# A change to a kernel

A Trainium2 kernel in raw Bass. Each change is traced through the code before it is run; then its result is given, and at the end why.

## The inputs

The reference program's inputs, by name, type and shape:

~~~text
L0_attn_x: float32 [2, 2048, 512]
L0_attn_in_proj_w: float32 [2048, 512]
L0_attn_conv_w: float32 [1024, 4]
L0_attn_conv_b: float32 [1024]
L0_attn_x_proj_w: float32 [1296, 1024]
L0_attn_dt_proj_w: float32 [16, 16]
L0_attn_dt_proj_b: float32 [16]
L0_attn_A_log: float32 [16]
L0_attn_D: float32 [16]
L0_attn_out_proj_w: float32 [512, 1024]
L0_ffn_w1: float32 [1408, 512]
L0_ffn_w2: float32 [1408, 512]
L0_ffn_w3: float32 [512, 1408]
~~~

## The kernel

This version passes the check below. Parts that the changes do not touch are left out, as marked.

~~~python
# ... lines 1 to 3 stand in the diff
from concourse import mybir
ACT = mybir.ActivationFunctionType
ALU = mybir.AluOpType
F32 = mybir.dt.float32
F16 = mybir.dt.float16
FP8 = mybir.dt.float8e4
P = 128
DMA = 16
XN_SCALE = 2.0 ** 5
W_SCALE = 2.0 ** 8
CONV_SCALE = 2.0 ** 7
S_SCALE = 2.0 * CONV_SCALE
Y_SCALE = 2.0 ** 10
XDT_SCALE = 2.0 ** 10
M_SCALE = 2.0 ** 6
# ... lines 19 to 25 stand in the diff
             "diag_mm": 16, "st_mm": 8, "y_turned": 8, "out_mm": 4, "up_mm": 22, "down_mm": 4,
             "hid_read": 8}
ACT_EVENTS = {"xt_hi": 4, "raw": 8, "acc": 8, "tap": 8, "silu_tanh": 8, "s_hi": 8, "z_tanh": 8,
              "bt": 1, "du": 1, "ct": 1, "xst_hi": 8, "st_hi": 8, "cst": 1, "ecs_dec": 2, "dst": 1, "btok": 1, "xs": 8, "xdt_hi": 8,
              "relu": 16, "exp": 16, "m_hi": 16, "yt_hi": 8, "up_tanh": 11, "hid_hi": 11}
DVE_EVENTS = {"stats": 4, "aggr": 4, "var_eps": 1, "rstd": 1, "xn": 4, "xt_lo": 4, "conv": 16,
              "silu": 8, "s_lo": 8, "gate": 8, "dt_step": 19, "cs_rest": 2, "bt_lo": 1, "ct_lo": 1, "xst_lo": 8, "st_lo": 8, "gt": 1,
              "xdt": 8, "xdt_lo": 8, "m_mult": 16, "m_lo": 16, "yoff": 8, "y_added": 8, "state": 8,
              "y_gated": 8, "yt_lo": 8, "attn": 4, "hid_f": 11, "hid_lo": 11, "out_ready": 4}
POOL_EVENTS = {"rstd_pow": 1, "halo_in": 8, "halo_out": 8, "convadd": 8, "skip": 8, "xe": 8,
# ... lines 36 to 47 stand in the diff
def mamba_ffn_block(nc, x, w_in, conv_w, conv_b, w_x, w_xdt, w_dt, dt_bias, a_log, d_skip, w_out,
                    w_ffn, ident, upper, out):
    batches, seqlen, dm = x.shape
# ... lines 51 to 53 left out
    ns = (w_x.shape[1] - di) // 2
    fh = (w_ffn.shape[1]) // (3 * dm) * P
    tb = 512
    nb = batches * seqlen // tb
    span = tb // batches
    chunks = tb // P
    kd, ki, kf = dm // P, di // P, fh // P
    taps = conv_w.shape[2]
    halo = taps - 1
    half = 512
    halves = di // half
# ... lines 65 to 68 left out
    assert batches == 2 and ns == P and chunks == 4 and dm == half and heads == 16
    assert kd == 4 and ki == 8 and kf == 11 and halo == 3
    pieces_per = kd * fh // half
# ... lines 72 to 84 stand in the diff
        D = {n: ctx.enter_context(nc.semaphore(n)) for n in
             ("ident_in", "taps_in", "small_in",
# ... lines 87 to 100 stand in the diff
        upp = sb("upp", [P, P])
        ones = sb("ones", [P, P])
# ... lines 103 to 114 left out
        banks = [ctx.enter_context(nc.psum_tensor(f"bank{n}", [P, half], F32)) for n in range(8)]
# ... lines 116 to 119 left out
        raw = [sb(f"raw{n}", [P, batches, halo + span]) for n in range(2)]
        tnh = [sb(f"tnh{n}", [P, tb]) for n in range(2)]
        full = [sb(f"full{n}", [P, tb]) for n in range(2)]
# ... lines 123 to 128 left out
        hid = arena[:].rearrange("p (k q t) -> p k q t", k=kf, q=2)
# ... lines 130 to 136 stand in the diff
        gt = sb("gt", [P, chunks, P])
        sml = {n: sb(n, [P, chunks, heads]) for n in
# ... lines 139 to 141 left out
        sums = nc.dram_tensor("sums", [chunks, heads, P], F32, kind="Internal").ap()
        csl = [sb(f"csl{g}", [P, hpg * P]) for g in range(2)]
        xs = [sb(f"xs{n}", [P, half]) for n in range(2)]
# ... lines 145 to 151 left out
        edc = [sb(f"edc{n}", [P, hpg * P]) for n in range(2)]
        mdc = [sb(f"mdc{n}", [P, 2, hpg * P], F16) for n in range(4)]
        branch = [t[:] for t in (*edc, *xs)]
        branch += [t[:].rearrange("p q t -> p (q t)").bitcast(F32) for t in mdc]
        yt = [sb(f"yt_{p}", [P, ki, P], F16) for p in ("hi", "lo")]
# ... lines 157 to 172 stand in the diff
            return t[:, h0:h0 + n].unsqueeze(2).to_broadcast([P, n, wide])
# ... lines 174 to 180 left out
        def slot(ring, n):
            return n % ring, (n // ring + 1) * DMA
        def c_bank(b):
# ... lines 184 to 191 stand in the diff
                    if c < 2:
                        sp.wait_ge(S["y_turned"], at(b - 1, "y_turned", 6 + c))
                    else:
# ... lines 195 to 244 stand in the diff
            def sums_out(b):
# ... lines 246 to 249 left out
                sp.dma_start(sums.rearrange("c h l -> h c l"),
                             cst[:].rearrange("h (c l) -> h c l", c=chunks)).then_inc(D["sums_out"], DMA)
# ... lines 252 to 263 left out
            def store(b, c):
                sp.wait_ge(S["out_ready"], at(b, "out_ready", c))
                sp.dma_start(rows(out, c, b), res[c][:]).then_inc(D[f"stored{c}"], DMA)
# ... lines 267 to 269 left out
            for dst, src in ((cw, conv_w), (cb, conv_b), (wdt, w_dt)):
                sp.dma_start(dst[:], src).then_inc(D["taps_in"], DMA)
# ... lines 272 to 275 left out
            for n in range(halves):
                sp.dma_start(full[n][0:heads, :], w_xdt[:, n * half:(n + 1) * half]).then_inc(
                    D["small_in"], DMA)
            sp.dma_start(upp[:], upper).then_inc(D["small_in"], DMA)
            for dst, src in ((dtb, dt_bias), (na, a_log), (dsk, d_skip)):
                sp.dma_start(dst[:], src.unsqueeze(0).to_broadcast([P, heads])).then_inc(
                    D["small_in"], DMA)
            sp.dma_start(bc_stage, w_x[:, bc].rearrange("(k p) n -> p k n", p=P)).then_inc(D["bc_in"], DMA)
            for n in range(halves * ki):
# ... lines 285 to 288 left out
                sp.dma_start(wx_stage[n], w_x[k * P:(k + 1) * P, hf * half:(hf + 1) * half]).then_inc(
                    D[f"wx_in{n % 8}"], DMA)
            for b in range(nb):
                cuts = prep_cuts()
                def aside():
# ... lines 294 to 301 stand in the diff
                    if u + 1 < len(units):
                        sums_in(b, u + 1)
                    for _ in range(4):
                        aside()
# ... lines 306 to 312 stand in the diff
                    if 1 <= m <= 4 and b < nb - 1:
                        load_x(b + 1, m - 1)
                for c in range(chunks):
                    store(b, c)
            for c in range(chunks):
                sp.wait_ge(D[f"stored{c}"], nb * DMA)
        def tensor_program(pe):
# ... lines 320 to 510 left out
            def ffn_up(b, m):
                for j in range(2):
                    if m >= 2 and j == 0:
                        pe.wait_ge(S["up_tanh"], at(b, "up_tanh", m - 2))
# ... lines 515 to 530 stand in the diff
                for m in range(kf):
                    for c in together:
# ... lines 533 to 535 left out
                        elif m == 0 and c == 1:
# ... lines 537 to 542 stand in the diff
                        if m == kf - 1:
                            i.then_inc(S["down_mm"], 1)
                        elif c == chunks - 1 and m < PER["hid_read"]:
# ... lines 546 to 548 left out
            for m in range(ki):
                x_branch(0, m)
                if m == 2:
# ... lines 552 to 557 left out
                    i.then_inc(S["w2_mm"], 1)
            pe.wait_ge(S["cleared"], 8)
            pe.wait_ge(S["ident_half"], 1)
            pe.wait_ge(S["z_lo"], kd)
            for b in range(nb):
# ... lines 563 to 581 stand in the diff
                    project(b, banks[3], di).then_inc(S["b_mm"], 1)
                    running_sums(b)
                    pe.wait_ge(S["acc"], at(b, "acc", 4))
                    project(b, c_bank(b), di + ns).then_inc(S["c_mm"], 1)
                turn_b(b)
                project_x(b, 0, lambda: gram(b))
                for u in range(len(units)):
# ... lines 589 to 601 left out
                    if u == 2 and b == 0:
                        pe.wait_ge(S["wout_lo"], ki)
                    if u and u % 2 == 0:
# ... lines 605 to 624 stand in the diff
                for together in ((0,), (1,), (2, 3)):
                    ffn_down(b, together, between)
        def scalar_program(act):
# ... lines 628 to 633 left out
            def x_branch(b, m):
                bk, r, tp = banks[4 + m % 4], raw[m % 2], (xdt, xst)[m % 2]
                act.wait_ge(S["branch_mm"], at(b, "branch_mm", m))
                if m >= 2:
# ... lines 638 to 643 stand in the diff
                    if m < 2:
                        act.wait_ge(S["m_lo"], at(b - 1, "m_lo", 14 + m))
                    elif m < 4:
                        act.wait_ge(S["y_skip"], at(b - 1, "y_skip", 4 + m))
                    else:
                        act.wait_ge(S["diag_mm"], at(b - 1, "diag_mm", 8 + m))
                act.activation(branch[m], bk[:], ACT.Identity, scale=cws[:, m:m + 1],
                               bias=cb[:, m:m + 1]).then_inc(S["acc"], 1)
                act.wait_ge(S["halo_in"], at(b, "halo_in", m))
                act.wait_ge(S["raw"], at(b, "raw", m))
# ... lines 654 to 662 left out
            def silu(b, m):
                act.wait_ge(S["conv"], at(b, "conv", 2 * m + 1))
# ... lines 665 to 668 left out
                act.activation(tnh[m % 2][:], branch[m], ACT.Tanh,
                               scale=0.5 / CONV_SCALE).then_inc(S["silu_tanh"], 1)
            def s_hi(b, m):
                act.wait_ge(S["silu"], at(b, "silu", m))
                if b == 0:
                    act.wait_ge(S["win_lo"], kd)
# ... lines 675 to 677 left out
            def win_hi(k):
                act.wait_ge(D[f"win_in{k}"], DMA)
                act.activation(win[0][:, k, 0:di], win_stage[k], ACT.Copy, scale=W_SCALE).then_inc(
                    S["win_hi"], 1)
            def z_hi(k):
                act.wait_ge(D[f"z_in{k}"], DMA)
                act.activation(win[0][:, k, di:2 * di], z_stage[k], ACT.Copy, scale=W_SCALE).then_inc(
                    S["z_hi"], 1)
            def wx_hi(n):
                hf, k = divmod(n, ki)
                act.wait_ge(D[f"wx_in{n % 8}"], (n // 8 + 1) * DMA)
                act.activation(wx[0][:, k, hf * half:(hf + 1) * half], wx_stage[n], ACT.Copy,
                               scale=W_SCALE).then_inc(S["wx_hi"], 1)
# ... lines 691 to 695 left out
            def project_z(b, u):
# ... lines 697 to 701 left out
                act.activation(tnh[u % 2][:], banks[1][:], ACT.Tanh,
                               scale=0.5 / (XN_SCALE * W_SCALE)).then_inc(S["z_tanh"], 1)
# ... lines 704 to 729 left out
            def decay(b, u):
                c, hf = units[u]
                for g in range(2):
# ... lines 733 to 735 left out
                    if u:
                        act.wait_ge(S["m_lo"], at(b, "m_lo", 2 * (u - 1) + g))
                    elif g:
                        act.wait_ge(S["s_lo"], at(b, "s_lo", 1))
                    for j in range(hpg):
                        h, cols = hf * hph + g * hpg + j, slice(j * P, (j + 1) * P)
                        i = act.activation(edc[g][:, cols], csl[g][:, cols], ACT.Relu, scale=-1.0,
                                           bias=sml["csv"][:, c, h:h + 1])
                    i.then_inc(S["relu"], 1)
                for g in range(2):
                    act.wait_ge(S["relu"], at(b, "relu", 2 * u + g))
                    act.activation(edc[g][:], edc[g][:], ACT.Exp, scale=-1.0).then_inc(S["exp"], 1)
                for g in range(2):
# ... lines 749 to 753 left out
                    act.mul(mdc[2 * (u % 2) + g][:, 0, :], edc[g][:], M_SCALE / B_SCALE ** 2).then_inc(S["m_hi"], 1)
            def turn_y(b, u):
# ... lines 756 to 760 left out
                elif u < halves and b == 0:
                    act.wait_ge(S["wx_lo"], ki)
# ... lines 763 to 765 left out
            def hid_hi(b, m):
# ... lines 767 to 771 left out
                act.copy(hid[:, m, 0, :], full[m % 2][:]).then_inc(S["hid_hi"], 1)
            def ffn_up(b, m):
# ... lines 774 to 776 left out
                else:
# ... lines 778 to 807 stand in the diff
            turned(0, (2, 3))
# ... lines 809 to 813 left out
            act.copy(idh[:], idn[:]).then_inc(S["ident_half"], 1)
            act.wait_ge(D["taps_in"], 3 * DMA)
            act.wait_ge(S["taps_scaled"], 3)
            for m in range(ki + 2):
# ... lines 818 to 828 left out
                if m == 2:
                    act.wait_ge(S["w2_mm"], 1)
                    act.activation(w2[:, :, 0, :], banks[1][:, 0:ki * heads].rearrange("p (k h) -> p k h", h=heads), ACT.Copy,
                                   scale=W_SCALE).then_inc(S["w2_hi"], 1)
                    act.wait_ge(D["small_in"], 6 * DMA)
                    act.activation(na[:], na[:], ACT.Exp).then_inc(S["na_exp"], 1)
                if m >= 2:
# ... lines 836 to 856 stand in the diff
                act.wait_ge(S["cst_mm"], at(b, "cst_mm", 0))
                if b:
                    act.wait_ge(D["sums_out"], b * DMA)
                act.copy(cst[:], banks[6][0:heads, :]).then_inc(S["cst"], 1)
# ... lines 861 to 867 stand in the diff
                act.copy(arena[:, after_s + 4 * tb:after_s + 6 * tb], banks[2][:].bitcast(F16)).then_inc(
# ... lines 869 to 891 left out
                for m in range(kf):
# ... lines 893 to 899 stand in the diff
                if b < nb - 1:
                    turned(b + 1)
                hid_hi(b, kf - 1)
# ... lines 903 to 912 left out
        def vector_program(dve):
# ... lines 914 to 918 left out
            def root(b):
                dve.wait_ge(S["aggr"], at(b, "aggr", 3))
                dve.tensor_scalar(rstd[:], mv[:, :, 1], 1e-5, None, ALU.add).then_inc(S["var_eps"], 1)
                if b == 0:
                    scale_taps()
                dve.wait_ge(S["rstd_pow"], at(b, "rstd_pow", 0))
                dve.tensor_scalar(rstd[:], rstd[:], XN_SCALE, None, ALU.mult).then_inc(S["rstd"], 1)
            def normalise(b, c):
                dve.wait_ge(S["rstd"], at(b, "rstd", 0))
                dve.tensor_scalar(xin[c][:], xin[c][:], mv[:, c, 0:1], rstd[:, c:c + 1],
                                  ALU.subtract, ALU.mult).then_inc(S["xn"], 1)
            def norm_step(b, n):
                if n < chunks:
                    statistics(b, n)
                elif n == chunks:
                    root(b)
                else:
                    normalise(b, n - chunks - 1)
            def turned(b, ks=range(kd)):
                for k in ks:
                    dve.wait_ge(S["xt_hi"], at(b, "xt_hi", k))
                    dve.tensor_tensor(xt[1][:, k, :], banks[4 + k][:], xt[0][:, k, :],
                                      ALU.subtract).then_inc(S["xt_lo"], 1)
# ... lines 942 to 973 left out
            def wx_lo(n):
# ... lines 975 to 1070 left out
            def decay(b, u):
# ... lines 1072 to 1079 left out
                for g in range(2):
                    md = mdc[2 * (u % 2) + g]
                    dve.wait_ge(S["m_hi"], at(b, "m_hi", 2 * u + g))
                    dve.scalar_tensor_tensor(out=md[:, 1, :], in0=edc[g][:], scalar=M_SCALE / B_SCALE ** 2,
                                             in1=md[:, 0, :], op0=ALU.mult,
                                             op1=ALU.subtract).then_inc(S["m_lo"], 1)
# ... lines 1086 to 1098 left out
            def scan(b, u):
                y_ = yac[u % 2]
                dve.wait_ge(S["y_skip"], at(b, "y_skip", u))
                dve.wait_ge(S["diag_mm"], at(b, "diag_mm", 2 * u + 1))
                dve.scalar_tensor_tensor(out=y_[:], in0=banks[4][:], scalar=1.0 / (M_SCALE * XDT_SCALE),
                                         in1=y_[:], op0=ALU.mult, op1=ALU.add).then_inc(S["y_added"], 1)
                dve.wait_ge(S["y_added"], at(b, "y_added", u))
                dve.tensor_tensor(y_[:], y_[:], gate[u % 2][:], ALU.mult).then_inc(S["y_gated"], 1)
            def turn_y(b, u):
# ... lines 1108 to 1110 left out
                dve.scalar_tensor_tensor(
                    out=yt[1][:, ks, :], in0=banks[7][:].rearrange("p (k t) -> p k t", k=per),
                    scalar=down, in1=yt[0][:, ks, :], op0=ALU.mult,
                    op1=ALU.subtract).then_inc(S["yt_lo"], 1)
            def project_out(b, j):
# ... lines 1116 to 1118 left out
                dve.scalar_tensor_tensor(out=res[c][:], in0=banks[7][:],
                                         scalar=1.0 / (Y_SCALE * W_SCALE), in1=res[c][:],
                                         op0=ALU.mult, op1=ALU.add).then_inc(S["attn"], 1)
            def ffn_up(b, m):
# ... lines 1123 to 1129 stand in the diff
            def hid_lo(b, m):
                dve.wait_ge(S["hid_hi"], at(b, "hid_hi", m))
                dve.tensor_tensor(hid[:, m, 1, :], full[m % 2][:], hid[:, m, 0, :],
                                  ALU.subtract).then_inc(S["hid_lo"], 1)
            def ffn_down(b, c):
                dve.wait_ge(S["down_mm"], at(b, "down_mm", c))
                dve.scalar_tensor_tensor(out=res[c][:], in0=banks[c][:], scalar=1.0 / HID_SCALE,
                                         in1=res[c][:], op0=ALU.mult, op1=ALU.add).then_inc(
# ... lines 1138 to 1176 stand in the diff
            turned(0, (2, 3))
# ... lines 1178 to 1182 left out
            for m in range(ki + 2):
# ... lines 1184 to 1191 left out
                if m == 2:
                    dve.wait_ge(S["w2_hi"], 1)
                    dve.scalar_tensor_tensor(out=w2[:, :, 1, :],
                                             in0=banks[1][:, 0:ki * heads].rearrange("p (k h) -> p k h", h=heads),
                                             scalar=W_SCALE, in1=w2[:, :, 0, :], op0=ALU.mult,
                                             op1=ALU.subtract).then_inc(S["w2_lo"], 1)
                    dve.wait_ge(S["na_exp"], 1)
                    dve.tensor_scalar(na[:], na[:], -1.0, None, ALU.mult).then_inc(S["na_neg"], 1)
# ... lines 1200 to 1202 left out
            dve.wait_ge(S["na_neg"], 1)
            for b in range(nb):
                cuts = prep_cuts()
                before = [("end", 0)]
                def aside():
                    if b == 0:
                        for kind, n in next(cuts):
                            prep_first(kind, n)
                            prep_second(*before[0])
                            before[0] = (kind, n)
# ... lines 1213 to 1225 stand in the diff
                dve.tensor_copy(v["csv"], banks[5][:, 0:w]).then_inc(S["cs_rest"], 1)
# ... lines 1227 to 1233 stand in the diff
                        wx_lo(n)
# ... lines 1235 to 1241 left out
                for u in range(len(units)):
# ... lines 1243 to 1258 left out
                    aside()
                    if u and u % 2 == 0:
                        project_out(b, u // 2 - 1)
# ... lines 1262 to 1272 stand in the diff
                    if m == 1:
# ... lines 1274 to 1279 stand in the diff
                def next_branch(m):
                    if b < nb - 1:
# ... lines 1282 to 1296 left out
        def gpsimd_program(pool):
            def root(b):
                pool.wait_ge(S["var_eps"], at(b, "var_eps", 0))
                if b == 0:
                    pool.wait_ge(S["half_set"], 1)
                pool.tensor_tensor(rstd[:], rstd[:], mhalf[:], ALU.pow).then_inc(S["rstd_pow"], 1)
            def x_branch(b, m):
                r, tp = raw[m % 2], (xdt, xst)[m % 2]
                if m >= 2:
                    pool.wait_ge(S["conv"], at(b, "conv", 2 * (m - 2) + 1))
                elif b:
# ... lines 1308 to 1313 stand in the diff
                pool.tensor_copy(hal[:, m, :, :], r[:, :, span:span + halo]).then_inc(S["halo_out"], 1)
                pool.wait_ge(S["acc"], at(b, "acc", m))
                pool.wait_ge(S["tap"], at(b, "tap", m))
                pool.tensor_tensor(branch[m], branch[m], tp[:], ALU.add).then_inc(S["convadd"], 1)
# ... lines 1318 to 1339 left out
            def scan(b, u):
                pool.wait_ge(S["yoff"], at(b, "yoff", u))
# ... lines 1342 to 1347 stand in the diff
                for part in state_parts[b]:
                    pool.memset(part[:], 0.0).then_inc(S["cleared"], 1)
            pool.memset(hal[:], 0.0).then_inc(S["cleared"], 1)
            pool.memset(ones[:], 1.0).then_inc(S["cleared"], 1)
            root(0)
            for m in range(ki):
# ... lines 1354 to 1367 stand in the diff
        block.tensor(tensor_program)
# ... lines 1369 to 1372 left out
def kernel(**inputs):
    import concourse.bacc as bacc
    from concourse.bass_utils import run_bass_kernel_spmd
    def get(name):
        return np.asarray(inputs[name])
# ... lines 1378 to 1383 stand in the diff
    cw = get("L0_attn_conv_w")
    ki = cw.shape[0] // P
    s_, l_ = np.arange(P)[:, None], np.arange(P)[None, :]
    upper = (s_ <= l_).astype(np.float32)
    arrays = {
# ... lines 1389 to 1393 left out
        "w_xdt": np.ascontiguousarray(w_x[di:di + heads]),
        "w_dt": np.ascontiguousarray(get("L0_attn_dt_proj_w").T),
        "dt_bias": get("L0_attn_dt_proj_b"),
# ... lines 1397 to 1403 stand in the diff
    nc = bacc.Bacc("TRN2", target_bir_lowering=False, num_devices=1, dynamic_dma_scratch_size=1024)
    args = [nc.dram_tensor(n, a.shape, mybir.dt.from_np(a.dtype), kind="ExternalInput").ap()
# ... lines 1406 to 1409 left out
~~~

## The check

Each version is built for the chip and then run in the instruction-level simulator with its race detector on. The run must end, and the outputs must be finite and agree with the reference within bounds. A version can fail by a data race, a semaphore race, a deadlock, NaN or inf, wrong values, a read of memory that it has not written, or a refusal by the build. The simulator fills memory that was never written with NaN and refuses most reads of bytes that still belong to an earlier tile.

## Change 1, to the kernel above

~~~diff
--- before.py
+++ after.py
@@ -1,3 +1,4 @@
+from collections import Counter
 from contextlib import ExitStack
 import numpy as np
 import concourse.bass as bass
@@ -19,7 +20,6 @@
 B_SCALE = 2.0 ** 6
 ST_SCALE = 2.0 ** 10
 XE_SCALE = 2.0 ** 10
-ROUND = 1.5 * 2.0 ** 23
 HID_SCALE = 2.0 * XN_SCALE
 PE_EVENTS = {"x_turned": 4, "branch_mm": 8, "z_mm": 8, "b_mm": 1, "dt_mm": 1, "c_mm": 1, "cs_mm": 1,
              "cst_mm": 1, "b_turned": 1, "g_mm": 1, "x_mm": 8, "off_mm": 8,
@@ -36,12 +36,10 @@
                "sd": 8, "y_skip": 8}
 ONCE = ("half_set", "cleared", "win_hi", "win_lo", "z_hi", "z_lo", "bc_hi", "bc_lo", "wx_hi", "wx_lo",
         "taps_scaled", "w2_mm", "w2_hi", "w2_lo",
-        "na_exp", "na_neg", "mag", "ident_half", "wout_hi", "wout_lo", "mag_sum", "mag_all", "gam", "rgam",
-        "tern_a", "tern_b", "tern_q")
+        "na_exp", "na_neg", "mag", "ident_half", "wout_hi", "wout_lo", "mag_sum", "mag_all", "gam", "bounds",
+        "below", "tern_q")
 PER = {**PE_EVENTS, **ACT_EVENTS, **DVE_EVENTS, **POOL_EVENTS}
-BESIDE_PROJ = [0, 0, 0]
-BESIDE_UNIT = [[3, 3, 3, 3], [3, 3, 3, 3], [3, 3, 3, 3], [2, 2, 2, 1],
-               [2, 1, 2, 1], [2, 1, 2, 1], [2, 1, 2, 1], [2, 2, 2, 1]]
+BESIDE_UNIT = [[2, 2, 2, 2]] * 7 + [[2, 1, 1, 2]]
 FOLLOWING = {(0, 5): 0, (0, 7): 1, (0, 9): 2, (1, 0): 3, (1, 2): 4, (1, 4): 5, (1, 6): 6, (1, 8): 7}
 def at(block, name, n):
     return block * PER[name] + n + 1
@@ -72,13 +70,19 @@
     n_ff = 3 * pieces_per
     beside_ffn = kf - 2
     units = [(c, hf) for c in (0, 2, 1, 3) for hf in range(halves)]
-    prep = [("mag", n) for n in range(12)] + [("wout", k) for k in range(ki)]
-    prep += [("mag", n) for n in range(12, n_ff)] + [("sums", 0), ("scales", 0)]
-    prep += [("tern", n) for n in range(n_ff - beside_ffn)] + [("end", 0)]
-    prep += [("tern", n) for n in range(n_ff - beside_ffn, n_ff)] + [("end", 0)]
-    assert sum(BESIDE_PROJ) + sum(map(sum, BESIDE_UNIT)) + kf - 1 == len(prep)
-    early = [p for p in prep if p[0] in ("mag", "wout")]
-    last_mag = [early.index(("mag", n)) for n in range(n_ff)]
+    def kinds(text):
+        count = Counter()
+        for kind in text.split():
+            kind = {"M": "mag", "O": "wout", "S": "sums", "B": "scales", "T": "tern"}[kind]
+            yield kind, count[kind]
+            count[kind] += 1
+    prep = list(kinds("M M M M M M M M  M M M O S O O O  O O O O M B M M  T M T M T M M M  T M T M T M T S "
+                      "M T M B T M M T  M T M T M M M M  M T S T B T " + "T T " * beside_ffn))
+    assert Counter(kind for kind, _ in prep) == {"mag": n_ff, "wout": ki, "sums": 3, "scales": 3, "tern": n_ff}
+    in_units = sum(map(sum, BESIDE_UNIT))
+    assert in_units + 2 * beside_ffn == len(prep)
+    loaded = [p for p in prep[:in_units] if p[0] in ("mag", "wout", "tern")]
+    n_early = sum(kind == "tern" for kind, _ in loaded)
     ctx = ExitStack()
     with ctx:
         S = {n: ctx.enter_context(nc.semaphore(n)) for n in (*PER, *ONCE)}
@@ -87,14 +91,14 @@
               *(f"x_in{n}" for n in range(4)), *(f"res_in{n}" for n in range(4)),
               *(f"stored{n}" for n in range(4)), *(f"win_in{n}" for n in range(4)),
               *(f"z_in{n}" for n in range(4)), "bc_in", *(f"wx_in{n}" for n in range(8)),
-              *(f"early{n}" for n in range(4)), *(f"late{n}" for n in range(3)),
+              *(f"early{n}" for n in range(4)),
               *(f"beside{n}" for n in range(4)), "sums_out", "sums_in0", "sums_in1")}
         def sb(name, shape, dt=F32):
             return ctx.enter_context(nc.sbuf_tensor(name, shape, dt))
         win = [sb(f"win_{p}", [P, kd, 2 * di], F16) for p in ("hi", "lo")]
         wx = [sb(f"wx_{p}", [P, ki, width], F16) for p in ("hi", "lo")]
         wo = [sb(f"wo_{p}", [P, ki, dm], F16) for p in ("hi", "lo")]
-        q12 = sb("q12", [P, 2, kd, fh], FP8)
+        q12 = sb("q12", [P, 2, kf, kd, P], FP8)
         q3 = sb("q3", [P, kf, dm], FP8)
         idn = sb("idn", [P, P])
         idh = sb("idh", [P, P], F16)
@@ -130,7 +134,7 @@
         win_stage = [arena[:, 2 * k * di:2 * (k + 1) * di].bitcast(F32) for k in range(kd)]
         z_stage = [wo[k // 2][:].rearrange("p k n -> p (k n)")[:, 2 * (k % 2) * di:2 * (k % 2 + 1) * di]
                    .bitcast(F32) for k in range(kd)]
-        bc_stage = q12[:].rearrange("p j k n -> p (j k n)")[:, 0:8 * ki * ns].bitcast(F32).rearrange(
+        bc_stage = q12[:].rearrange("p j m k n -> p (j m k n)")[:, 0:8 * ki * ns].bitcast(F32).rearrange(
             "p (k n) -> p k n", k=ki)
         wx_later = [q3[:].rearrange("p k n -> p (k n)")[:, 4 * n * half:4 * (n + 1) * half].bitcast(F32)
                     for n in range(2)]
@@ -157,16 +161,14 @@
         res = [sb(f"res{c}", [P, dm]) for c in range(chunks)]
         wdt = sb("wdt", [heads, heads])
         asum = sb("asum", [P, 3, pieces_per])
-        tsum, gam, rgam = (sb(n, [P, 3]) for n in ("tsum", "gam", "rgam"))
+        tsum, gam, above, under = (sb(n, [P, 3]) for n in ("tsum", "gam", "above", "under"))
         wx_stage = [t[:] for t in res] + wx_later
         wx_stage += [t[:].rearrange("p k t -> p (k t)").bitcast(F32) for t in yt]
         wx_stage += [z_stage[n // 2][:, (n % 2) * half:(n % 2 + 1) * half] for n in range(8)]
-        early_ring = [full[0], full[1], res[1], res[3]]
-        late_ring = [full[0], full[1], res[3]]
-        ffn_ring = [edc[0], edc[1], xs[0], xs[1]]
+        raw_flat = [r[:].rearrange("p b t -> p (b t)")[:, 0:half] for r in raw]
+        ring = [full[0][:], full[1][:], *raw_flat]
+        ffn_ring = [*raw_flat, edc[0][:], edc[1][:]]
         bc = slice(di, di + 2 * ns)
-        q_flat = [q12[:, 0].rearrange("p k n -> p (k n)"), q12[:, 1].rearrange("p k n -> p (k n)"),
-                  q3[:].rearrange("p k n -> p (k n)")]
         unscale = 1.0 / (S_SCALE * W_SCALE)
         down = Y_SCALE / (2.0 * XN_SCALE * W_SCALE)
         def heads_over(t, h0, n, wide):
@@ -184,8 +186,17 @@
             return banks[4] if b else banks[0]
         def prep_cuts():
             left = list(prep)
-            for n in (*BESIDE_PROJ, *(n for unit in BESIDE_UNIT for n in unit), *[1] * (kf - 1)):
+            for n in (*(n for unit in BESIDE_UNIT for n in unit), *[2] * beside_ffn):
                 yield [left.pop(0) for _ in range(n)]
+        def signs(n):
+            j, m = divmod(n, pieces_per)
+            return q3[:, m, :] if j == 2 else q12[:, j, m].rearrange("p k n -> p (k n)")
+        def landing(kind, n):
+            if kind == "tern" and n >= n_early:
+                s, landed = slot(4, n - n_early)
+                return ffn_ring[s], D[f"beside{s}"], landed
+            s, landed = slot(4, loaded.index((kind, n)))
+            return ring[s], D[f"early{s}"], landed
         def sync_program(sp):
             def load_x(b, c):
                 if b:
@@ -195,50 +206,38 @@
                         sp.wait_ge(S["y_gated"], at(b - 1, "y_gated", 4 + c))
                 sp.dma_start(xin[c][:], rows(x, c, b)).then_inc(D[f"x_in{c}"], DMA)
             def load_prep(kind, n):
-                if kind == "mag" or kind == "wout":
-                    use = early.index((kind, n))
-                    s, _ = slot(4, use)
-                    if use < 2:
-                        sp.wait_ge(S["w2_mm"], 1)
-                    elif use < 4:
-                        sp.wait_ge(S["wx_lo"], 2 * use - 3 + 1)
+                if kind not in ("mag", "wout", "tern"):
+                    return
+                place, sem, _ = landing(kind, n)
+                if kind == "tern" and n >= n_early:
+                    use = n - n_early
+                    if use >= 4:
+                        sp.wait_ge(S["tern_q"], n - 3)
+                    elif use >= 2:
+                        sp.wait_ge(S["m_lo"], at(0, "m_lo", 12 + use))
                     else:
-                        was, m = early[use - 4]
+                        sp.wait_ge(S["tern_q"], n_early)
+                        sp.wait_ge(S["mag"], n_ff)
+                else:
+                    use = loaded.index((kind, n))
+                    if use >= 4:
+                        was, m = loaded[use - 4]
                         if was == "mag":
                             sp.wait_ge(S["mag"], m + 1)
+                        elif was == "wout":
+                            sp.wait_ge(S["wout_lo"], m + 1)
                         else:
-                            sp.wait_ge(S["wout_lo"], m + 1)
-                    if kind == "mag":
-                        src = w_ffn[:, n * half:(n + 1) * half]
+                            sp.wait_ge(S["tern_q"], m + 1)
+                    elif use >= 2:
+                        sp.wait_ge(S["conv"], at(0, "conv", 2 * ki - 1))
                     else:
-                        src = w_out[n * P:(n + 1) * P, :]
-                    sp.dma_start(early_ring[s][:], src).then_inc(D[f"early{s}"], DMA)
-                elif kind == "tern" and n < n_ff - beside_ffn:
-                    s, _ = slot(3, n)
-                    if n >= 3:
-                        sp.wait_ge(S["tern_q"], n - 2)
-                    else:
-                        sp.wait_ge(S["mag"], n_ff)
-                    sp.dma_start(late_ring[s][:], w_ffn[:, n * half:(n + 1) * half]).then_inc(
-                        D[f"late{s}"], DMA)
-                elif kind == "tern":
-                    s, _ = slot(4, n - (n_ff - beside_ffn))
-                    if n - (n_ff - beside_ffn) >= 4:
-                        sp.wait_ge(S["tern_q"], n - 3)
-                    elif s < 2:
-                        sp.wait_ge(S["m_lo"], at(0, "m_lo", 14 + s))
-                    else:
-                        sp.wait_ge(S["y_skip"], at(0, "y_skip", 4 + s))
-                    sp.dma_start(ffn_ring[s][:], w_ffn[:, n * half:(n + 1) * half]).then_inc(
-                        D[f"beside{s}"], DMA)
+                        sp.wait_ge(S["w2_mm"], 1)
+                src = w_out[n * P:(n + 1) * P, :] if kind == "wout" else w_ffn[:, n * half:(n + 1) * half]
+                sp.dma_start(place, src).then_inc(sem, DMA)
             def load_res(b, j):
                 c = units[2 * j][0]
                 if b:
                     sp.wait_ge(D[f"stored{c}"], b * DMA)
-                elif c == 3:
-                    sp.wait_ge(S["tern_q"], n_ff - beside_ffn)
-                elif c == 1:
-                    sp.wait_ge(S["mag"], n_ff)
                 else:
                     sp.wait_ge(S["wx_lo"], c + 1)
                 sp.dma_start(res[c][:], rows(x, c, b)).then_inc(D[f"res_in{c}"], DMA)
@@ -294,8 +293,6 @@
                     if b == 0:
                         for kind, n in next(cuts):
                             load_prep(kind, n)
-                for _ in BESIDE_PROJ:
-                    aside()
                 sums_out(b)
                 sums_in(b, 0)
                 for u in range(len(units)):
@@ -306,7 +303,7 @@
                     if u and u % 2 == 0:
                         load_res(b, u // 2 - 1)
                 for m in range(kf):
-                    if m:
+                    if 1 <= m <= beside_ffn:
                         aside()
                     if m == 1:
                         load_res(b, 3)
@@ -515,16 +512,18 @@
                     elif m >= 2:
                         pe.wait_ge(S["hid_f"], at(b, "hid_f", m - 2))
                     elif m == 1 and j == 1 and b == 0:
-                        pe.wait_ge(S["gam"], 1)
+                        pe.wait_ge(S["gam"], 3)
                     elif m == 0 and j == 0:
                         pe.wait_ge(S["xs"], at(b, "xs", 7))
                     elif m == 0:
                         pe.wait_ge(S["gate"], at(b, "gate", 7))
+                    if b == 0:
+                        pe.wait_ge(S["tern_q"], j * pieces_per + m + 1)
                     n = 0
                     for k in range(kd):
                         for part in xt:
                             n += 1
-                            i = pe.matmul(banks[2 * (m % 2) + j][:], q12[:, j, k, m * P:(m + 1) * P],
+                            i = pe.matmul(banks[2 * (m % 2) + j][:], q12[:, j, m, k, :],
                                           part[:, k, :], start=(n == 1), stop=(n == 2 * kd))
                     i.then_inc(S["up_mm"], 1)
             def ffn_down(b, together, between):
@@ -537,6 +536,8 @@
                             pe.wait_ge(S["hid_f"], at(b, "hid_f", 10))
                         if c == 0:
                             pe.wait_ge(S["hid_lo"], at(b, "hid_lo", m))
+                        if c == b == 0:
+                            pe.wait_ge(S["tern_q"], 2 * pieces_per + m + 1)
                         for p in range(2):
                             i = pe.matmul(banks[c][:], hid[:, m, p, c * P:(c + 1) * P], q3[:, m, :],
                                           start=(m == p == 0), stop=(m == kf - 1 and p == 1))
@@ -563,19 +564,18 @@
                 cuts = prep_cuts()
                 def aside():
                     if b == 0:
-                        for kind, _ in next(cuts):
+                        for kind, j in next(cuts):
                             if kind == "scales":
                                 pe.wait_ge(S["gt"], at(0, "gt", 0))
-                                pe.wait_ge(S["mag_sum"], 1)
-                                pe.matmul(banks[3][:, 0:3], ones[:], tsum[:],
+                                if j:
+                                    pe.wait_ge(S["gam"], j)
+                                pe.wait_ge(S["mag_sum"], j + 1)
+                                pe.matmul(banks[3][:, 0:1], ones[:], tsum[:, j:j + 1],
                                           start=True, stop=True).then_inc(S["mag_all"], 1)
-                aside()
                 project_z(b, 0)
                 if b == 0:
                     project_first()
-                    aside()
                     running_sums(b)
-                    aside()
                 else:
                     project_dt(b)
                     pe.wait_ge(S["out_ready"], at(b - 1, "out_ready", 3))
@@ -605,20 +605,14 @@
                         project_out(b, u // 2 - 1)
                     if u + 2 < len(units):
                         project_z(b, u + 2)
-                if b == 0:
-                    pe.wait_ge(S["tern_q"], 2 * pieces_per)
                 for m in range(kf):
                     ffn_up(b, m)
-                    if m:
-                        aside()
                     if m == 0:
                         turn_y(b, 7)
                     if m == 1:
                         project_out(b, 3)
                 if b < nb - 1:
                     turn(b + 1)
-                if b == 0:
-                    pe.wait_ge(S["tern_q"], n_ff)
                 def between(c, m):
                     if b < nb - 1 and (c, m) in FOLLOWING:
                         x_branch(b + 1, FOLLOWING[c, m])
@@ -638,6 +632,8 @@
                     act.wait_ge(S["conv"], at(b, "conv", 2 * (m - 2) + 1))
                 elif b:
                     act.wait_ge(S["conv"], at(b - 1, "conv", 2 * (m + 6) + 1))
+                if b == 1 and m == 0:
+                    act.wait_ge(S["tern_q"], n_ff)
                 act.activation(r[:, :, halo:], bk[:].rearrange("p (b t) -> p b t", b=batches),
                                ACT.Copy, scale=1.0 / (XN_SCALE * W_SCALE)).then_inc(S["raw"], 1)
                 if b:
@@ -778,30 +774,17 @@
                     act.wait_ge(S["gate"], at(b, "gate", 6 + m))
                 act.activation(tnh[m % 2][:], banks[2 * (m % 2)][:], ACT.Tanh,
                                scale=0.5 / XN_SCALE).then_inc(S["up_tanh"], 1)
-            def prep_first(kind, n):
+            def prep(kind, n):
                 if kind == "mag":
-                    s, landed = slot(4, early.index((kind, n)))
+                    place, sem, landed = landing(kind, n)
                     j, i = divmod(n, pieces_per)
-                    act.wait_ge(D[f"early{s}"], landed)
-                    act.activation(early_ring[s][:], early_ring[s][:], ACT.Abs,
-                                   accum_out=asum[:, j, i:i + 1]).then_inc(S["mag"], 1)
+                    act.wait_ge(sem, landed)
+                    act.activation(place, place, ACT.Abs, accum_out=asum[:, j, i:i + 1]).then_inc(S["mag"], 1)
                 elif kind == "wout":
-                    s, landed = slot(4, early.index((kind, n)))
-                    act.wait_ge(D[f"early{s}"], landed)
+                    place, sem, landed = landing(kind, n)
+                    act.wait_ge(sem, landed)
                     act.wait_ge(S["wx_lo"], halves * ki)
-                    act.activation(wo[0][:, n, :], early_ring[s][:], ACT.Copy, scale=W_SCALE).then_inc(
-                        S["wout_hi"], 1)
-            def prep_second(kind, n):
-                if kind == "tern":
-                    j, i = divmod(n, pieces_per)
-                    if n < n_ff - beside_ffn:
-                        buf = late_ring[n % 3]
-                    else:
-                        buf = ffn_ring[(n - (n_ff - beside_ffn)) % 4]
-                    act.wait_ge(S["tern_b"], n + 1)
-                    act.wait_ge(S["wx_lo"], halves * ki)
-                    act.activation(q_flat[j][:, i * half:(i + 1) * half], buf[:], ACT.Copy,
-                                   bias=-ROUND, saturate=False).then_inc(S["tern_q"], 1)
+                    act.activation(wo[0][:, n, :], place, ACT.Copy, scale=W_SCALE).then_inc(S["wout_hi"], 1)
             win_hi(0)
             turned(0, (0, 1))
             win_hi(1)
@@ -836,21 +819,16 @@
                     s_hi(0, m - 2)
             for b in range(nb):
                 cuts = prep_cuts()
-                before = [("end", 0)]
                 def aside():
                     if b == 0:
                         for kind, n in next(cuts):
-                            prep_first(kind, n)
-                            prep_second(*before[0])
-                            before[0] = (kind, n)
+                            prep(kind, n)
                 project_z(b, 0)
-                aside()
                 act.wait_ge(S["dt_step"], at(b, "dt_step", 2))
                 act.activation(v["du"], v["dab"], ACT.Exp, scale=-1.0).then_inc(S["du"], 1)
                 if b == 0:
                     for n in range(ki, halves * ki):
                         wx_hi(n)
-                aside()
                 act.wait_ge(S["b_mm"], at(b, "b_mm", 0))
                 act.mul(bt[0], banks[3][:], unscale * B_SCALE).then_inc(S["bt"], 1)
                 w = chunks * heads
@@ -861,7 +839,6 @@
                 act.wait_ge(S["cs_mm"], at(b, "cs_mm", 0))
                 act.activation(v["ecs"], banks[5][:, 0:w], ACT.Exp).then_inc(S["ecs_dec"], 1)
                 act.activation(v["dec"], banks[5][:, w:2 * w], ACT.Exp).then_inc(S["ecs_dec"], 1)
-                aside()
                 act.wait_ge(S["c_mm"], at(b, "c_mm", 0))
                 act.mul(ct[0], c_bank(b)[:], unscale * B_SCALE).then_inc(S["ct"], 1)
                 act.wait_ge(S["b_turned"], at(b, "b_turned", 0))
@@ -893,7 +870,7 @@
                     if m:
                         hid_hi(b, m - 1)
                     ffn_up(b, m)
-                    if m:
+                    if 1 <= m <= beside_ffn:
                         aside()
                     if m == 0:
                         turn_y(b, 7)
@@ -1123,7 +1100,8 @@
                 dve.wait_ge(S["up_tanh"], at(b, "up_tanh", m))
                 dve.wait_ge(S["up_mm"], at(b, "up_mm", 2 * m + 1))
                 if b == 0 and m < 2:
-                    dve.wait_ge(S["tern_q"], n_ff - beside_ffn - 2 + m)
+                    dve.wait_ge(S["tern_q"], n_early)
+                    dve.wait_ge(S["mag"], n_ff)
                 dve.scalar_tensor_tensor(out=full[m % 2][:], in0=tnh[m % 2][:], scalar=1.0,
                                          in1=banks[2 * (m % 2) + 1][:], op0=ALU.add,
                                          op1=ALU.mult).then_inc(S["hid_f"], 1)
@@ -1138,39 +1116,33 @@
                                              S["out_ready"], 1)
             def prep_first(kind, n):
                 if kind == "sums":
-                    dve.wait_ge(S["mag"], n_ff)
-                    dve.reduce_sum(tsum[:], asum[:], mybir.AxisListType.X).then_inc(S["mag_sum"], 1)
+                    dve.wait_ge(S["mag"], (n + 1) * pieces_per)
+                    dve.reduce_sum(tsum[:, n:n + 1], asum[:, n, :], mybir.AxisListType.X).then_inc(
+                        S["mag_sum"], 1)
                 elif kind == "scales":
-                    dve.wait_ge(S["mag_all"], 1)
-                    dve.tensor_scalar(gam[:], banks[3][:, 0:3], 1.0 / (dm * fh), 1e-8,
+                    dve.wait_ge(S["mag_all"], n + 1)
+                    dve.tensor_scalar(gam[:, n:n + 1], banks[3][:, 0:1], 1.0 / (dm * fh), 1e-8,
                                       ALU.mult, ALU.add).then_inc(S["gam"], 1)
-                    dve.wait_ge(S["gam"], 1)
-                    dve.reciprocal(rgam[:], gam[:]).then_inc(S["rgam"], 1)
-                elif kind == "tern":
-                    j = n // pieces_per
-                    if n < n_ff - beside_ffn:
-                        s, landed = slot(3, n)
-                        buf = late_ring[s]
-                        dve.wait_ge(D[f"late{s}"], landed)
-                    else:
-                        s, landed = slot(4, n - (n_ff - beside_ffn))
-                        buf = ffn_ring[s]
-                        dve.wait_ge(D[f"beside{s}"], landed)
-                    if n == 0:
-                        dve.wait_ge(S["rgam"], 1)
-                    dve.tensor_scalar(buf[:], buf[:], rgam[:, j:j + 1], ROUND,
-                                      ALU.mult, ALU.add).then_inc(S["tern_a"], 1)
-                    dve.wait_ge(S["tern_a"], n + 1)
-                    dve.tensor_scalar(buf[:], buf[:], ROUND + 1.0, ROUND - 1.0,
-                                      ALU.min, ALU.max).then_inc(S["tern_b"], 1)
+                    dve.wait_ge(S["gam"], n + 1)
+                    dve.tensor_scalar(above[:, n:n + 1], gam[:, n:n + 1], 0.5, None, ALU.mult).then_inc(
+                        S["bounds"], 1)
+                    dve.tensor_scalar(under[:, n:n + 1], gam[:, n:n + 1], -0.5, None, ALU.mult).then_inc(
+                        S["bounds"], 1)
             def prep_second(kind, n):
                 if kind == "wout":
+                    place, _, _ = landing(kind, n)
                     dve.wait_ge(S["wout_hi"], n + 1)
-                    dve.scalar_tensor_tensor(out=wo[1][:, n, :], in0=early_ring[early.index((kind, n)) % 4][:],
-                                             scalar=W_SCALE, in1=wo[0][:, n, :], op0=ALU.mult,
+                    dve.scalar_tensor_tensor(out=wo[1][:, n, :], in0=place, scalar=W_SCALE,
+                                             in1=wo[0][:, n, :], op0=ALU.mult,
                                              op1=ALU.subtract).then_inc(S["wout_lo"], 1)
-            for n in range(2 * chunks + 1):
-                norm_step(0, n)
+                elif kind == "tern":
+                    place, _, _ = landing(kind, n)
+                    j = n // pieces_per
+                    dve.wait_ge(S["bounds"], 2 * (j + 1))
+                    dve.wait_ge(S["below"], n + 1)
+                    dve.scalar_tensor_tensor(out=signs(n), in0=place, scalar=above[:, j:j + 1],
+                                             in1=signs(n), op0=ALU.is_gt,
+                                             op1=ALU.subtract, saturate=False).then_inc(S["tern_q"], 1)
             win_lo(0)
             turned(0, (0, 1))
             win_lo(1)
@@ -1213,13 +1185,11 @@
                 if b == 0:
                     for n in range(3):
                         wx_lo(n)
-                aside()
                 softplus(b)
                 if b == 0:
                     for n in range(3, ki):
                         wx_lo(n)
                 project_z(b, 0)
-                aside()
                 part_b(b)
                 w = chunks * heads
                 dve.wait_ge(S["ecs_dec"], at(b, "ecs_dec", 1))
@@ -1227,7 +1197,6 @@
                 dve.wait_ge(S["cs_rest"], at(b, "cs_rest", 0))
                 dve.tensor_tensor(v["cs"], banks[5][:, w:2 * w], v["csv"],
                                   ALU.subtract).then_inc(S["cs_rest"], 1)
-                aside()
                 part_c(b)
                 if b == 0:
                     for n in range(ki, halves * ki):
@@ -1262,11 +1231,14 @@
                     if u + 2 < len(units):
                         project_z(b, u + 2)
                     split_state(b, u)
+                if b == 0:
+                    prep_second(*before[0])
+                    before[0] = ("end", 0)
                 for m in range(kf):
                     if m:
                         hid_lo(b, m - 1)
                     ffn_up(b, m)
-                    if m:
+                    if 1 <= m <= beside_ffn:
                         aside()
                     if m == 0:
                         turn_y(b, 7)
@@ -1274,6 +1246,8 @@
                         project_out(b, 3)
                     if 1 <= m <= 9 and b < nb - 1:
                         norm_step(b + 1, m - 1)
+                if b == 0:
+                    prep_second(*before[0])
                 if b < nb - 1:
                     turned(b + 1)
                 hid_lo(b, kf - 1)
@@ -1308,6 +1282,8 @@
                     pool.wait_ge(S["conv"], at(b - 1, "conv", 2 * (m + 6) + 1))
                 else:
                     pool.wait_ge(S["cleared"], 7)
+                if b == 1 and m == 0:
+                    pool.wait_ge(S["tern_q"], n_ff)
                 pool.tensor_copy(r[:, :, 0:halo], hal[:, m, :, :]).then_inc(S["halo_in"], 1)
                 pool.wait_ge(S["halo_in"], at(b, "halo_in", m))
                 pool.wait_ge(S["raw"], at(b, "raw", m))
@@ -1342,6 +1318,15 @@
                 pool.wait_ge(S["skip"], at(b, "skip", u))
                 pool.tensor_tensor(yac[u % 2][:], yac[u % 2][:], xs[u % 2][:],
                                    ALU.add).then_inc(S["y_skip"], 1)
+            def prep(kind, n):
+                if kind == "tern":
+                    place, sem, landed = landing(kind, n)
+                    j = n // pieces_per
+                    pool.wait_ge(sem, landed)
+                    pool.wait_ge(S["bounds"], 2 * (j + 1))
+                    pool.tensor_scalar(signs(n), place, under[:, j:j + 1], None, ALU.is_lt,
+                                       saturate=False).then_inc(
+                        S["below"], 1)
             pool.memset(mhalf[:], -0.5).then_inc(S["half_set"], 1)
             for b in range(batches):
                 pool.memset(state[b][:], 0.0).then_inc(S["cleared"], 1)
@@ -1354,14 +1339,26 @@
                 x_branch(0, m)
             pool.wait_ge(D["small_in"], 6 * DMA)
             for b in range(nb):
+                cuts = prep_cuts()
+                def aside():
+                    if b == 0:
+                        for kind, n in next(cuts):
+                            prep(kind, n)
                 project_x(b, 0)
                 for u in range(len(units)):
                     before_chunk(b, u)
+                    aside()
                     scan(b, u)
+                    aside()
+                    aside()
                     if u + 1 < len(units):
                         project_x(b, u + 1)
+                    aside()
+                for m in range(1, beside_ffn + 1):
+                    aside()
+                    if m == 5 and b < nb - 1:
+                        root(b + 1)
                 if b < nb - 1:
-                    root(b + 1)
                     for m in range(ki):
                         x_branch(b + 1, m)
         block = ctx.enter_context(nc.Block())
@@ -1378,6 +1375,9 @@
     def tiles(w):
         n, k = w.shape
         return np.ascontiguousarray(w.T.reshape(k // P, P, n).transpose(1, 0, 2).reshape(P, -1))
+    def tiles_by_row(w):
+        n, k = w.shape
+        return np.ascontiguousarray(w.reshape(n // P, P, k // P, P).transpose(3, 0, 2, 1).reshape(P, -1))
     heads = 16
     w_x = get("L0_attn_x_proj_w")
     di = w_x.shape[1]
@@ -1397,7 +1397,8 @@
         "a_log": get("L0_attn_A_log"),
         "d_skip": get("L0_attn_D"),
         "w_out": np.ascontiguousarray(get("L0_attn_out_proj_w").T),
-        "w_ffn": np.concatenate([tiles(get(f"L0_ffn_w{n}")) for n in (1, 2, 3)], axis=1),
+        "w_ffn": np.concatenate([tiles_by_row(get("L0_ffn_w1")), tiles_by_row(get("L0_ffn_w2")),
+                                 tiles(get("L0_ffn_w3"))], axis=1),
         "ident": np.eye(P, dtype=np.float32),
         "upper": upper,
     }
~~~

### Trace

1. The hunks, in order.
- Header: adds the `Counter` import and drops `ROUND`. `ONCE` swaps `rgam`, `tern_a` and `tern_b` for `bounds` and `below`. `BESIDE_PROJ` goes and `BESIDE_UNIT` is new.
- Plan: `prep` is built from a string, with `loaded` and `n_early`; the `late*` DMA semaphores go.
- Buffers: `q12` becomes `[P, 2, kf, kd, P]`, and `bc_stage` is re-flattened. `above` and `under` replace `rgam`. `ring` is full0, full1, raw0, raw1; `ffn_ring` is raw0, raw1, edc0, edc1.
- Sync: `load_prep` and `load_res` have new waits.
- PE: `tern_q` waits move to each matmul group; three one-column scale matmuls go to bank 3.
- ACT: `prep_second` is gone; `x_branch` gains a `tern_q` wait.
- DVE: `sums` and `scales` run per matrix, the ternary step is second half only, and two lines calling `norm_step(0, n)` are removed.
- Pool: a comparison step `prep`, asides, and `root(b + 1)` at m == 5.
- Host: `tiles_by_row` for w1 and w2.

2. Do the plan counts agree? `pieces_per` = 4·1408/512 = 11, so `n_ff` = 33. M per unit is 8, 3, 3, 5, 3, 4, 6, 1 = 33. O is 4 + 4 = 8, and S and B are 3 each. T is 3, 4, 3, 2, 3 = 15 in units 3 to 7, plus 18 = 33. The total is 80, and `BESIDE_UNIT` sums to 56 + 6 = 62, plus 2·9 = 80. Both asserts hold, and `n_early` = 15.

3. Are the statistics ready in time? S0 stands after M10 and waits for mag ≥ 11. S1 ends unit 4, after 22 M. S2 in unit 7 follows M32. T0 in unit 3 follows B0 in unit 2, T11 in unit 6 follows B1 in unit 5, and T22 falls in the FFN after B2. `bounds` reaches 2, 4, 6, matching `2 * (j + 1)`.

4. Does the layout match the host? `reshape(11, P, 4, P).transpose(3, 0, 2, 1)` orders the columns m, k, n. Piece m has 512 columns and lands in `q12[:, j, m]`; PE reads `q12[:, j, m, k, :]`. For w3, piece m is one k tile, which is `q3[:, m, :]`. `bc_stage` takes 8192 of 11264 bytes, which fits.

5. Are the values the same? Pool writes 1 where w < −gam/2; DVE computes (w > gam/2) minus that. The result is +1, 0 or −1, and a tie gives 0, as rounding half to even did.

6. Can the raw buffers be overwritten early as ring slots 2 and 3? The first use waits for `at(0, "conv", 15)` = 16, the last conv of block 0. Pool's `halo_out` read precedes `convadd` in Pool's program; the conv that should consume `convadd` is in lines left out. Return to block 1 is guarded by `act.wait_ge(S["tern_q"], n_ff)` and the same wait on Pool. That ACT wait also precedes the write of branch[0] = edc0, so slots 2 and 3 of `ffn_ring` are covered too.

7. Does `root(b + 1)` on Pool at m == 5 lock with DVE? Pool's asides through m = 5 compare pieces 15 to 24. Loading piece 24 needs `tern_q` ≥ 21, that is, piece 20 finished. DVE at m = 5 has finished through 23, using `below` ≥ 24, which Pool supplies before its root. DVE then issues `var_eps`. Nothing circular there.

8. What went out with the DVE hunk? The removed lines are `for n in range(2 * chunks + 1):` and `norm_step(0, n)`. They stood at program level, just before `win_lo(0)`, and are not part of the old `prep_second`. The new hunk header states 33 lines, and the 33 printed new lines run from the `out_ready` tail to `win_lo(1)` with no such loop. So is block 0's normalisation issued somewhere else? The other printed call is `norm_step(b + 1, m - 1)`, whose smallest block is 1. The omitted lines are unchanged from the passing version, where a second block 0 normalisation would count `aggr`, `var_eps`, `rstd` and `xn` twice. The diff adds no replacement.

9. What did those nine calls supply? n = 0..3 are `statistics(0, n)`, n = 4 is `root(0)`, and n = 5..8 are `normalise(0, 0..3)`. They increment `aggr`, `var_eps`, `rstd` and `xn`. `root(0)` alone runs the printed `if b == 0: scale_taps()`, so the `taps_scaled` increments go as well.

10. Follow the waits. Pool calls `root(0)` before its x branches, and there `pool.wait_ge(S["var_eps"], at(b, "var_eps", 0))` needs 1. ACT reaches `act.wait_ge(S["taps_scaled"], 3)` before any x branch; the value stays 0. DVE starts with `win_lo(0)` and `turned(0, (0, 1))`, waiting for `xt_hi` ≥ 1. The PE wait behind it is in a part left out. Suppose that even passed: DVE's later block 1 root comes after all of block 0's units. Those need ACT output that ACT can only give beyond its `taps_scaled` wait. In the `m` loop DVE waits for `w2_hi`, which ACT issues only after that wait. So DVE cannot reach FFN m = 5. The circle is closed on printed lines.

11. Is another failure met earlier? Pool's comparison reads and writes SBUF only, so no PSUM rule is touched. The bank 3 matmul waits for `gt` and, for j > 0, for `gam` ≥ j, and FFN m = 1, j = 1 waits for `gam` ≥ 3. Whether the build accepts `saturate=False` on the comparison instructions cannot be settled from the printed lines; the Trainium skill does not say. If it does, the run stalls in the prologue, before any new ring access executes.

12. Weighing: the plan, layout, ring reuse and root move hold up on the printed lines. The dropped block 0 normalisation is certain on every schedule: Pool waits for `var_eps` and ACT for `taps_scaled`, and neither increment can ever be issued. A refusal over the compare operands is only possible. The forecast is a deadlock.

Verdict before the run: it deadlocks (chance of passing: 3 in 100).

### Result

The version deadlocked.

~~~text
DeadlockException: Deadlock detected!
simulate(): machine quiescent with 56 timeline(s) still parked — deadlock:
  core 0 I-10738: parked on SemWait { wait: SyncWait { sync_type: semaphore, id: 100, ant_name: Some("x_turned"), wait_mode: sem_ge_imm, wait_value: Some(1), wait_reg: None }, receive_overhead_ns: 8 }
  core 0 I-15025: parked on SemWait { wait: SyncWait { sync_type: semaphore, id: 119, ant_name: Some("xt_hi"), wait_mode: sem_ge_imm, wait_value: Some(1), wait_reg: None }, receive_overhead_ns: 7 }
[cut]
~~~

## Trying a fix

Steps 8 to 10 found this fault. The message's `x_turned` ≥ 1 and `xt_hi` ≥ 1 are its first two parked waits of 56, the rest being cut; both likely stand behind `xn`, which no instruction raises in block 0. A repair must issue `norm_step(0, n)` nine times before `win_lo(0)`.

~~~diff
--- before.py
+++ after.py
@@ -1144,4 +1144,6 @@
                                              in1=signs(n), op0=ALU.is_gt,
                                              op1=ALU.subtract, saturate=False).then_inc(S["tern_q"], 1)
+            for n in range(2 * chunks + 1):
+                norm_step(0, n)
             win_lo(0)
             turned(0, (0, 1))
~~~

The two restored lines issue the four statistics, the root with `scale_taps()`, and the four normalisations of block 0, so `var_eps`, `taps_scaled` and `xn` rise and the prologue can proceed. The new risk is what the stall hid: the ring reuse of the raw buffers, the bank 3 scale matmuls and the order of asides now run for the first time. The counts traced for them agree on the printed lines, but waits in left-out parts could still expose a race. Chance of passing: 77 in 100.

The patched version passed the check.

The run confirms that the two restored lines cure the deadlock and that the version ends with values within bounds; it was not run on a chip. They give up nothing of the change. "A repair must issue `norm_step(0, n)` nine times before `win_lo(0)`" is too strict: likely anything before `turned(0, (0, 1))` serves. "which no instruction raises in block 0" overlooks `norm_step(b + 1, m - 1)`, queued too late. The link to `xn` guesses at left-out waits.

## Why change 1 failed

The rule comes from the code: a wait never ends if its increment is never issued, or is queued behind that wait. Before the change, the program-level calls of `norm_step(0, n)` stood ahead of `turned(0, (0, 1))` on DVE's queue and raised `var_eps`, for which Pool's `root(0)` waits. The change deleted them, and the only other printed call, `norm_step(b + 1, m - 1)`, is queued behind DVE's wait for `xt_hi`. A chip would hang as well: the Trainium skill's hang guide names unsatisfiable semaphore waits as a cause.

The trace in hindsight. The forecast was right. Step 8 decided it by asking what else went out with the hunk, and step 9 listed the nine calls correctly.

Step 10's "ACT reaches `act.wait_ge(S["taps_scaled"], 3)`" and step 12's "ACT for `taps_scaled`" do not describe the run. `turned(0, ...)` stands earlier in ACT's program, and likely parks it on `x_turned`. The value of `taps_scaled` would still have stayed 0.

Steps 9 and 10 rest on left-out lines for the body of `scale_taps` and PE's turning wait. The counts in steps 2, 3, 6 and 7 recount correctly.

The patched version settles step 11's doubt: the build accepts `saturate=False` on the comparisons. It also ran the in-place use of `signs(n)`, the new rings and the moved `root(b + 1)`, with no race found and with values within bounds.

To carry over. When a hunk replaces the bodies of helper functions, check whether program-level calls next to them were deleted too. For each deleted call, list the semaphores it incremented. For each wait on them, check that enough other increments remain that can be issued without that wait having ended, on whichever engine they stand.
